# A change to a kernel

A Trainium2 kernel in raw Bass. Each change is traced through the code before it is run; then its result is given, and at the end why.

## The inputs

From the reference program:

~~~python
kernel_name = 'mk_adj_ffn_d1_adj_r2_af7ca8'
~~~

The reference program's inputs, by name, type and shape:

~~~text
x: float32 [16, 512, 128]
adj: int32 [16, 512, 512]
L0_gnn_W: float32 [128, 128]
L0_gnn_a: float32 [1, 256]
L0_ffn_Wr: float32 [128, 8]
L0_ffn_br: float32 [8]
L0_ffn_W1: float32 [8, 128, 256]
L0_ffn_b1: float32 [8, 256]
L0_ffn_W2: float32 [8, 256, 128]
L0_ffn_b2: float32 [8, 128]
L0_ffn_gamma: float32 [128]
L0_ffn_beta: float32 [128]
~~~

## The kernel

This version passes the check below. Parts that the changes do not touch are left out, as marked.

~~~python
from contextlib import ExitStack
import concourse.bass as bass
from concourse import mybir
F32 = mybir.dt.float32
BF16 = mybir.dt.bfloat16
I32 = mybir.dt.int32
U32 = mybir.dt.uint32
ALU = mybir.AluOpType
ACT = mybir.ActivationFunctionType
AX_X = mybir.AxisListType.X
P = 128
MASKED = float(2**53)
ALPHA = 0.2
LN_EPS = 1e-5
CAPACITY_FACTOR = 1.25
TOP_K = 2
def batch_at(half, n):
    h = half + n // 2
    return 2 * h + n % 2, h, n % 2
def gat_moe_kernel(nc, x, adj, gnn_w, gnn_a, w_router, b_router, w1, b1, w2, b2, gamma, beta, out):
    B, N, D = x.shape
    E, _, F = w1.shape
    T = N // P
    FC = F // P
    KC = TOP_K * FC
    WHX = D + 2
    BANK = 512
# ... lines 28 to 32 left out
    with ExitStack() as ctx:
        def sb(name, shape, dt=F32):
            return ctx.enter_context(nc.sbuf_tensor(name, shape, dt))
        def psum(name, shape, dt=F32):
            return ctx.enter_context(nc.psum_tensor(name, shape, dt))
        def sem(name):
            return ctx.enter_context(nc.semaphore(name))
# ... lines 40 to 43 left out
        ident = sb("ident", [P, P])
        ones = sb("ones", [P, P])
# ... lines 46 to 48 left out
        a_dst = sb("a_dst", [P, 1])
        a_dst_wide = sb("a_dst_wide", [P, P])
        wh_weights = sb("wh_weights", [P, D + 1])
        dst_weights = sb("dst_weights", [P, P])
        beta_less_one = sb("beta_less_one", [P, D])
# ... lines 54 to 88 left out
        rstd3 = [sb(f"rstd3_{i}", [P, T]) for i in range(2)]
        wr_sb = sb("wr_sb", [P, E])
        br_sb = sb("br_sb", [B, E])
        b1_sb = sb("b1_sb", [E, F])
        b2_sb = sb("b2_sb", [E, D])
        expert_iota = sb("expert_iota", [B, E])
        expert_col = sb("expert_col", [E, 1])
        r_logit = sb("r_logit", [B, E])
        r_scaled = sb("r_scaled", [B, E])
        r_exp = sb("r_exp", [B, E])
        r_weight = sb("r_weight", [B, E])
        r_scale = sb("r_scale", [B, E])
        r_s1 = sb("r_s1", [B, 4])
        r_s2 = sb("r_s2", [B, 4])
        top_val = sb("top_val", [B, 8])
        top_idx = sb("top_idx", [B, 8], U32)
        top_idxf = sb("top_idxf", [B, 8])
        top_w = sb("top_w", [B, 4])
        onehot = sb("onehot", [B, TOP_K, E])
        w_dense = sb("w_dense", [B, E])
        w_diag = sb("w_diag", [B, B, TOP_K])
        onehot_t = sb("onehot_t", [E, B, TOP_K])
        w_dense_t = sb("w_dense_t", [E, B])
        expert_row = sb("expert_row", [1, B * TOP_K], I32)
        gate_bc = sb("gate_bc", [P, B * TOP_K])
        b1_sel = sb("b1_sel", [P, FC, B * TOP_K])
        b2_mix = adj_sb[0][:].rearrange("p t n -> p (t n)").bitcast(F32).rearrange("p (b d) -> p b d", d=D)
        w1s = [sb(f"w1s{i}", [P, TOP_K, F]) for i in range(2)]
        w2r = [sb(f"w2r{i}", [P, TOP_K, FC, D]) for i in range(2)]
        w2s = [sb(f"w2s{i}", [P, TOP_K, FC, D]) for i in range(2)]
        hidden = [masked_dst, leaky]
# ... lines 120 to 123 left out
        tr_ps = banks[:, 0, :]
        dst_ps = banks[:, 1, :]
# ... lines 126 to 129 left out
        r2_ps = banks[:, 1, :]
# ... lines 131 to 135 left out
        s_gw = sem("gnn_weights_loaded")
        s_rw = sem("router_weights_loaded")
        s_gb = sem("gamma_beta_loaded")
        s_const = sem("pool_constants")
        s_ident = sem("identity_zeroed")
        s_dconst = sem("vector_constants")
        s_prep_ps = sem("gnn_weights_in_psum")
        s_prep = sem("gnn_weights_ready")
# ... lines 144 to 173 left out
        s_x2k = [sem("x2_kept0"), sem("x2_kept1")]
        s_rps = sem("router_psum")
        s_rdve = sem("router_vector")
        s_ract = sem("router_scalar")
        s_idx = sem("expert_row_ready")
        s_b2mix = sem("b2_mix_ready")
        s_w = [sem("expert_weights0"), sem("expert_weights1")]
        s_hid_ps = sem("hidden_in_psum")
        s_hid = sem("hidden_ready")
        s_w2 = sem("w2_scaled")
        s_x2b = sem("x2b_ready")
        s_y = sem("y_in_psum")
        s_z = sem("z_ready")
        s_bn3 = sem("bn3_stats")
        s_mv3 = sem("mean_var3")
        s_rstd3 = sem("rstd3_ready")
        s_zg = sem("zg_ready")
        s_o = sem("out_ready")
        s_store = [sem("out_stored0"), sem("out_stored1")]
        def pipeline(engine, step, first, last, lead, lag):
            lo = first + lead + (first + lead) % 2
            hi = last - lag + 1
            hi -= hi % 2
            for i in range(first, lo):
                step(0, i)
            with engine.Fori(lo // 2, hi // 2) as half:
                step(half, 0)
                step(half, 1)
            for i in range(hi, last + 1):
                step(0, i)
        def in_range(half, n):
            return not isinstance(half, int) or 0 <= 2 * half + n < B
        s_met = {e.engine: sem(f"waits_met_{name}") for name, e in
                 (("sync", nc.sync), ("gpsimd", nc.gpsimd), ("vector", nc.vector))}
        router_steps = {}
        FIRST, LAST = -2, B + 1
        LEAD, LAG = 6, 4
        def waits_met(engine):
            engine.sem_inc(s_met[engine.engine], 1)
        block = ctx.enter_context(nc.Block())
        @block.sync
        def _(sp):
            def load_x(half, n):
                b, h, par = batch_at(half, n)
                if not isinstance(half, int) or b >= 2:
                    sp.wait_ge(s_x[par], 16 * h)
                    waits_met(sp)
                sp.dma_start(x_all[:, b, :].rearrange("p (t d) -> p t d", t=T), x_dram[b]).then_inc(s_x[par], 16)
            def load_adj(half, n):
                b, h, par = batch_at(half, n)
                if not isinstance(half, int) or b >= 2:
                    sp.wait_ge(s_mask, b - 1)
                    waits_met(sp)
                sp.dma_start(adj_sb[par][:], adj_dram[b]).then_inc(s_adj[par], 16)
            load_x(0, 0)
            load_x(0, 1)
            sp.dma_start(gnn_w_sb[:], gnn_w).then_inc(s_gw, 16)
            sp.dma_start(a_src[:], gnn_a[0:1, 0:D].rearrange("a d -> d a")).then_inc(s_gw, 16)
            sp.dma_start(a_dst[:], gnn_a[0:1, D:2 * D].rearrange("a d -> d a")).then_inc(s_gw, 16)
            load_adj(0, 0)
            load_adj(0, 1)
            sp.dma_start(beta_less_one[:], beta.rearrange("(a d) -> a d", a=1).to_broadcast([P, D])).then_inc(s_gb, 16)
            sp.dma_start(gamma_bc[:], gamma.rearrange("(a d) -> a d", a=1).to_broadcast([P, D])).then_inc(s_gb, 16)
            sp.dma_start(wr_sb[:], w_router).then_inc(s_rw, 16)
            sp.dma_start(br_sb[:], b_router.rearrange("(a e) -> a e", a=1).to_broadcast([B, E])).then_inc(s_rw, 16)
            sp.dma_start(b1_sb[:], b1).then_inc(s_rw, 16)
            sp.dma_start(b2_sb[:], b2).then_inc(s_rw, 16)
            load_x(0, 2)
            load_x(0, 3)
            def step(half, n):
                if in_range(half, n + 2) and not (isinstance(half, int) and 2 * half + n + 2 < 2):
                    load_adj(half, n + 2)
                if in_range(half, n + 4) and not (isinstance(half, int) and 2 * half + n + 4 < 4):
                    load_x(half, n + 4)
                if in_range(half, n - 2):
                    b, h, par = batch_at(half, n - 2)
                    sp.wait_ge(s_x2, T * b + T)
                    sp.wait_ge(s_x1, 2 * b + 2)
                    waits_met(sp)
                    sp.dma_start(x_all[:, b, :], x2s[par][:]).then_inc(s_x2k[par], 16)
            pipeline(sp, step, FIRST, LAST, LEAD, LAG + 2)
            def load_experts(half, n):
                b, h, par = batch_at(half, n)
                e0 = sp.value_load(expert_row[0:1, bass.ds(b * TOP_K, 1)], min_val=0, max_val=E - 1)
                e1 = sp.value_load(expert_row[0:1, bass.ds(b * TOP_K + 1, 1)], min_val=0, max_val=E - 1)
                if not isinstance(half, int) or b >= 2:
                    sp.wait_ge(s_hid_ps, KC * (b - 1))
                    waits_met(sp)
                    sp.wait_ge(s_w2, TOP_K * (b - 1))
                    waits_met(sp)
                for k, e in enumerate((e0, e1)):
                    sp.dma_start(w1s[par][:, k, :], w1[e]).then_inc(s_w[par], 16)
                    sp.dma_start(w2r[par][:, k, :, :], w2[e].rearrange("(c p) d -> p c d", p=P)).then_inc(s_w[par], 16)
            sp.wait_ge(s_idx, 1)
            load_experts(0, 0)
            load_experts(0, 1)
            def step2(half, n):
                if in_range(half, n + 1) and not (isinstance(half, int) and 2 * half + n + 1 < 2):
                    load_experts(half, n + 1)
            pipeline(sp, step2, 0, B - 2, 4, 1)
        @block.gpsimd
        def _(pool):
            count = [0]
            nc.gpsimd.memset(ident[:], 0.0).then_inc(s_ident, 1)
            pool.wait_ge(s_ident, 1)
            nc.gpsimd.affine_select(out=ident[:], in_=ident[:], compare_op=ALU.not_equal, fill=1.0, base=0,
                                    pattern=[[-1, P]], channel_multiplier=1).then_inc(s_const, 1)
            nc.gpsimd.memset(minus_half[:], -0.5).then_inc(s_const, 1)
            nc.gpsimd.iota(expert_iota[:], pattern=[[1, E]], base=0, channel_multiplier=0,
                           allow_small_or_imprecise_dtypes=True).then_inc(s_const, 1)
            nc.gpsimd.iota(expert_col[:], pattern=[[1, 1]], base=0, channel_multiplier=1,
                           allow_small_or_imprecise_dtypes=True).then_inc(s_const, 1)
            pool.wait_ge(s_gb, 32)
            nc.gpsimd.tensor_scalar(beta_less_one[:], beta_less_one[:], -1.0, 1.0, ALU.add, ALU.mult).then_inc(s_const, 1)
            pool.wait_ge(s_const, 5)
            def norm1_scalars(half, n):
                b, h, par = batch_at(half, n)
                base = 3 * b
                if not isinstance(half, int) or b >= 1:
                    pool.wait_ge(s_rstd1, 2 * b)
                if not isinstance(half, int) or b >= 2:
                    pool.wait_ge(s_xn, T * (b - 1))
                pool.wait_ge(s_mv1, T * b + T)
                waits_met(pool)
                nc.gpsimd.tensor_scalar(veps1[:], mv1[par][:, :, 1], LN_EPS, 1.0, ALU.add, ALU.mult).then_inc(s_pch1, 1)
                pool.wait_ge(s_pch1, base + 1)
                nc.gpsimd.tensor_tensor(rstd1[par][:], veps1[:], minus_half[:], ALU.pow).then_inc(s_pch1, 1)
                pool.wait_ge(s_pch1, base + 2)
                nc.gpsimd.tensor_tensor(mr1[:], mv1[par][:, :, 0], rstd1[par][:], ALU.mult).then_inc(s_pch1, 1)
                pool.wait_ge(s_pch1, base + 3)
                waits_met(pool)
                nc.gpsimd.tensor_scalar(nb1[par][:], mr1[:], -1.0, 0.0, ALU.mult, ALU.add).then_inc(s_rstd1, 2)
            def norm2(half, n):
                b, h, par = batch_at(half, n)
                base = 3 * b
                if not isinstance(half, int) or b >= 1:
                    pool.wait_ge(s_x2, T * b)
                if not isinstance(half, int) or b >= 2:
                    pool.wait_ge(s_x2t_ps, b - 1)
                    pool.wait_ge(s_x2k[par], 16 * h)
                pool.wait_ge(s_mv2, T * b + T)
                waits_met(pool)
                nc.gpsimd.tensor_scalar(veps2[:], mv2[par][:, :, 1], LN_EPS, 1.0, ALU.add, ALU.mult).then_inc(s_pch2, 1)
                nc.gpsimd.tensor_scalar(nm2[:], mv2[par][:, :, 0], -1.0, 0.0, ALU.mult, ALU.add).then_inc(s_pch2, 1)
                pool.wait_ge(s_pch2, base + 2)
                nc.gpsimd.tensor_tensor(rstd2[:], veps2[:], minus_half[:], ALU.pow).then_inc(s_pch2, 1)
                pool.wait_ge(s_pch2, base + 3)
                waits_met(pool)
                for t in range(T):
                    tile = slice(t * D, (t + 1) * D)
                    nc.gpsimd.tensor_scalar(x2s[par][:, tile], x1s[par][:, tile], nm2[:, t:t + 1], rstd2[:, t:t + 1],
                                            ALU.add, ALU.mult).then_inc(s_x2, 1)
                nc.gpsimd.tensor_tensor(x1b_all[:, b, :].rearrange("p (t d) -> p t d", t=T),
                                        x1s[par][:].rearrange("p (t d) -> p t d", t=T),
                                        beta_less_one[:].unsqueeze(1).to_broadcast([P, T, D]), ALU.add).then_inc(s_x1b, 1)
            def step(half, n):
                if in_range(half, n - 2):
                    norm2(half, n - 2)
                if in_range(half, n + 2):
                    norm1_scalars(half, n + 2)
            pipeline(pool, step, FIRST, LAST, LEAD, LAG)
            def step2(half, n):
                if in_range(half, n):
                    b, h, par = batch_at(half, n)
                    if isinstance(half, int) and b == 0:
                        for q in range(2):
                            pool.wait_ge(s_x2k[q], 16 * (B // 2))
                        pool.wait_ge(s_b2mix, 1)
                    if not isinstance(half, int) or b >= 2:
                        pool.wait_ge(s_z, b - 1)
                    nc.gpsimd.tensor_tensor(x2b[par].rearrange("p (t d) -> p t d", t=T),
                                            x_all[:, b, :].rearrange("p (t d) -> p t d", t=T),
                                            b2_mix[:, b, :].unsqueeze(1).to_broadcast([P, T, D]), ALU.add).then_inc(s_x2b, 1)
                if in_range(half, n - 1):
                    b, h, par = batch_at(half, n - 1)
                    if not isinstance(half, int) or b >= 1:
                        pool.wait_ge(s_rstd3, b)
                    if not isinstance(half, int) or b >= 2:
                        pool.wait_ge(s_o, T * (b - 1))
                    pool.wait_ge(s_mv3, T * b + T)
                    waits_met(pool)
                    nc.gpsimd.tensor_scalar(veps3[:], mv3[par][:, :, 1], LN_EPS, 1.0, ALU.add, ALU.mult).then_inc(s_pch3, 1)
                    pool.wait_ge(s_pch3, b + 1)
                    nc.gpsimd.tensor_tensor(rstd3[par][:], veps3[:], minus_half[:], ALU.pow).then_inc(s_rstd3, 1)
            pipeline(pool, step2, 0, B, 4, 2)
        @block.vector
        def _(dve):
            nc.vector.memset(ones[:], 1.0).then_inc(s_dconst, 1)
            for i in range(2):
                nc.vector.memset(whx[i][:], 1.0).then_inc(s_dconst, 1)
            dve.wait_ge(s_gw, 48)
            nc.vector.tensor_copy(a_dst_wide[:], a_dst[:, 0:1].to_broadcast([P, P])).then_inc(s_dconst, 1)
            dve.wait_ge(s_prep_ps, 1)
            nc.vector.tensor_copy(wh_weights[:, 0:D + 1], tr_ps[:, 0:D + 1]).then_inc(s_prep, 1)
            nc.vector.tensor_copy(dst_weights[:], dst_ps[:, 0:P]).then_inc(s_prep, 1)
            def stats1(half, n):
                b, h, par = batch_at(half, n)
                dve.wait_ge(s_x[par], 16 * h + 16)
                if not isinstance(half, int) or b >= 1:
                    dve.wait_ge(s_mv1, T * b)
                if not isinstance(half, int) or b >= 2:
                    dve.wait_ge(s_rstd1, 2 * (b - 1))
                for t in range(T):
                    nc.vector.bn_stats(bn1[:, t, :], x_all[:, b, t * D:(t + 1) * D]).then_inc(s_bn1, 1)
            def aggregate1(half, n):
                b, h, par = batch_at(half, n)
                dve.wait_ge(s_bn1, T * b + T)
                waits_met(dve)
                for t in range(T):
                    nc.vector.bn_aggr(mv1[par][:, t, :], bn1[:, t, :]).then_inc(s_mv1, 1)
            def make_mask(half, n):
                b, h, par = batch_at(half, n)
                dve.wait_ge(s_adj[par], 16 * h + 16)
                if not isinstance(half, int) or b >= 1:
                    dve.wait_ge(s_md, T * b)
                nc.vector.tensor_scalar(mask[:].rearrange("p t (c k) -> p t c k", c=T),
                                        adj_sb[par][:].rearrange("p t (k c) -> p t c k", c=T),
                                        0.0, -MASKED, ALU.is_le, ALU.mult).then_inc(s_mask, 1)
            def masked_max(half, n):
                b, h, par = batch_at(half, n)
# ... lines 394 to 404 left out
            def shifts(half, n):
# ... lines 406 to 408 left out
                dve.wait_ge(s_md, T * b + T)
                nc.vector.tensor_tensor(z_max[:], src, dst_max[:], ALU.add).then_inc(s_dch, 1)
                dve.wait_ge(s_dch, 4 * b + 1)
                nc.vector.scalar_tensor_tensor(out=row_max[:], in0=z_max[:], scalar=ALPHA, in1=z_max[:],
                                               op0=ALU.mult, op1=ALU.max).then_inc(s_dch, 1)
                dve.wait_ge(s_dch, 4 * b + 2)
                nc.vector.tensor_tensor(shift_pos[:], src, row_max[:], ALU.subtract).then_inc(s_dch, 1)
                nc.vector.scalar_tensor_tensor(out=shift_neg[:], in0=src, scalar=ALPHA, in1=row_max[:],
                                               op0=ALU.mult, op1=ALU.subtract).then_inc(s_dch, 1)
            def logits(half, n):
                b, h, par = batch_at(half, n)
                dve.wait_ge(s_dch, 4 * b + 4)
                for t in range(T):
                    dve.wait_ge(s_leaky, T * b + t + 1)
                    if not isinstance(half, int) or b >= 1:
                        dve.wait_ge(s_lt, T * (b - 1) + t + 1)
                    nc.vector.scalar_tensor_tensor(out=logit[:, t, :], in0=masked_dst[:, t, :],
                                                   scalar=shift_pos[:, t:t + 1], in1=leaky[:, t, :],
                                                   op0=ALU.add, op1=ALU.max).then_inc(s_logit, 1)
            def normalize(half, n):
                b, h, par = batch_at(half, n)
                dve.wait_ge(s_av, T * b + T)
                if not isinstance(half, int) or b >= 1:
                    dve.wait_ge(s_hatt, 2 * b)
                    dve.wait_ge(s_hexp, b)
                    dve.wait_ge(s_x1, 2 * b)
                nc.vector.reciprocal(inv_sum[:], av_ps[:, :, D]).then_inc(s_hatt, 1)
                dve.wait_ge(s_hatt, 2 * b + 1)
                nc.vector.tensor_tensor(h_att[:], av_ps[:, :, 0:D], inv_sum[:].unsqueeze(2).to_broadcast([P, T, D]),
                                        ALU.mult).then_inc(s_hatt, 1)
            def residual1(half, n):
                b, h, par = batch_at(half, n)
                dve.wait_ge(s_hatt, 2 * b + 2)
                nc.vector.scalar_tensor_tensor(out=x1_part[:], in0=h_att[:].rearrange("p t d -> p (t d)"), scalar=0.0,
                                               in1=x_all[:, b, :], op0=ALU.max, op1=ALU.add).then_inc(s_x1, 1)
                dve.wait_ge(s_hexp, b + 1)
                dve.wait_ge(s_x1, 2 * b + 1)
                if not isinstance(half, int) or b >= 2:
                    dve.wait_ge(s_x1b, b - 1)
                    dve.wait_ge(s_bn2, T * (b - 1))
                nc.vector.scalar_tensor_tensor(out=x1s[par][:], in0=h_exp[:], scalar=1.0, in1=x1_part[:],
                                               op0=ALU.min, op1=ALU.add).then_inc(s_x1, 1)
            def stats2(half, n):
                b, h, par = batch_at(half, n)
                dve.wait_ge(s_x1, 2 * b + 2)
                if not isinstance(half, int) or b >= 1:
                    dve.wait_ge(s_mv2, T * b)
                if not isinstance(half, int) or b >= 2:
                    dve.wait_ge(s_x2, T * (b - 1))
                for t in range(T):
                    nc.vector.bn_stats(bn2[:, t, :], x1s[par][:, t * D:(t + 1) * D]).then_inc(s_bn2, 1)
            def aggregate2(half, n):
                b, h, par = batch_at(half, n)
                dve.wait_ge(s_bn2, T * b + T)
                waits_met(dve)
                for t in range(T):
                    nc.vector.bn_aggr(mv2[par][:, t, :], bn2[:, t, :]).then_inc(s_mv2, 1)
# ... lines 466 to 485 left out
            rc = [0]
            def link(ins):
                rc[0] += 1
                ins.then_inc(s_rdve, 1)
                dve.wait_ge(s_rdve, rc[0])
            def row_softmax(src, dst, s, n_act):
                link(nc.vector.reduce_max(s[:, 0:1], src, AX_X))
                link(nc.vector.tensor_scalar(s[:, 1:2], s[:, 0:1], -1.0, None, ALU.mult))
                dve.wait_ge(s_ract, n_act)
                link(nc.vector.reduce_sum(s[:, 2:3], r_exp[:], AX_X))
                link(nc.vector.reciprocal(s[:, 3:4], s[:, 2:3]))
                link(nc.vector.tensor_scalar(dst, r_exp[:], s[:, 3:4], None, ALU.mult))
            dve.wait_ge(s_rw, 64)
            dve.wait_ge(s_rps, 1)
            link(nc.vector.scalar_tensor_tensor(out=r_logit[:], in0=r_ps[0:B, 0:E], scalar=1.0 / N, in1=br_sb[:],
                                                op0=ALU.mult, op1=ALU.add))
            row_softmax(r_logit[:], r_weight[:], r_s1, 1)
            dve.wait_ge(s_rps, 2)
            link(nc.vector.tensor_scalar(r_scale[:], r2_ps[0:B, 0:E], float(N), None, ALU.mult))
            link(nc.vector.reciprocal(r_scale[:], r_scale[:]))
            link(nc.vector.tensor_scalar(r_scale[:], r_scale[:], capacity, 1.0, ALU.mult, ALU.min))
            link(nc.vector.tensor_tensor(r_scaled[:], r_weight[:], r_scale[:], ALU.mult))
            row_softmax(r_scaled[:], r_weight[:], r_s2, 2)
            link(nc.vector.max(top_val[:], r_weight[:]))
            link(nc.vector.max_index(top_idx[:], top_val[:], r_weight[:]))
            link(nc.vector.tensor_copy(top_idxf[:], top_idx[:]))
            link(nc.vector.tensor_tensor(top_w[:, 0:1], top_val[:, 1:2], top_val[:, 0:1], ALU.subtract))
            dve.wait_ge(s_ract, 3)
            link(nc.vector.tensor_scalar(top_w[:, 0:1], top_w[:, 1:2], 1.0, None, ALU.add))
            link(nc.vector.reciprocal(top_w[:, 2:3], top_w[:, 0:1]))
            link(nc.vector.tensor_tensor(top_w[:, 3:4], top_w[:, 2:3], top_w[:, 1:2], ALU.mult))
            for k in range(TOP_K):
                link(nc.vector.tensor_scalar(onehot[:, k, :], expert_iota[:], top_idxf[:, k:k + 1], None, ALU.is_equal))
                link(nc.vector.tensor_scalar(w_diag[:, :, k], ident[0:B, 0:B], top_w[:, 2 + k:3 + k], None, ALU.mult))
            link(nc.vector.tensor_scalar(w_dense[:], onehot[:, 0, :], top_w[:, 2:3], None, ALU.mult))
            link(nc.vector.scalar_tensor_tensor(out=w_dense[:], in0=onehot[:, 1, :], scalar=top_w[:, 3:4],
                                                in1=w_dense[:], op0=ALU.mult, op1=ALU.add))
            router_ready = rc[0]
            dve.wait_ge(s_rps, 3)
            for k in range(TOP_K):
                link(nc.vector.tensor_copy(onehot_t[:, :, k], r_ps[0:E, 16 * k:16 * k + B]))
            link(nc.vector.tensor_copy(w_dense_t[:], r_ps[0:E, 32:32 + B]))
            link(nc.vector.tensor_copy(gate_bc[:], r_ps[:, 64:64 + B * TOP_K]))
            transposed = rc[0]
            dve.wait_ge(s_rps, 4)
            nc.vector.tensor_copy(expert_row[:], r2_ps[0:1, 0:B * TOP_K]).then_inc(s_idx, 1)
            link(nc.vector.tensor_copy(b1_sel[:], r2_ps[:, 64:64 + FC * B * TOP_K].rearrange("p (c n) -> p c n", c=FC)))
            router_steps["ready"], router_steps["transposed"], router_steps["selected"] = router_ready, transposed, rc[0]
            dve.wait_ge(s_rps, 5)
            nc.vector.tensor_copy(b2_mix[:], b2_ps).then_inc(s_b2mix, 1)
            def scale_w2(half, n):
                b, h, par = batch_at(half, n)
                dve.wait_ge(s_w[par], 64 * h + 64)
                if not isinstance(half, int) or b >= 2:
                    dve.wait_ge(s_y, b - 1)
                for k in range(TOP_K):
                    nc.vector.tensor_scalar(w2s[par][:, k], w2r[par][:, k], gate_bc[:, bass.ds(b * TOP_K + k, 1)], None,
                                            ALU.mult).then_inc(s_w2, 1)
            def stats3(half, n):
                b, h, par = batch_at(half, n)
                dve.wait_ge(s_y, b + 1)
                dve.wait_ge(s_x2b, b + 1)
                if not isinstance(half, int) or b >= 2:
                    dve.wait_ge(s_zg, T * (b - 1))
                nc.vector.tensor_tensor(zs[par], y_ps[par], x2b[par], ALU.add).then_inc(s_z, 1)
                dve.wait_ge(s_z, b + 1)
                if not isinstance(half, int) or b >= 1:
                    dve.wait_ge(s_mv3, T * b)
                if not isinstance(half, int) or b >= 2:
                    dve.wait_ge(s_rstd3, b - 1)
                for t in range(T):
                    nc.vector.bn_stats(bn3[:, t, :], zs[par][:, t * D:(t + 1) * D]).then_inc(s_bn3, 1)
                dve.wait_ge(s_bn3, T * b + T)
                waits_met(dve)
                for t in range(T):
                    nc.vector.bn_aggr(mv3[par][:, t, :], bn3[:, t, :]).then_inc(s_mv3, 1)
            def finish(half, n):
                b, h, par = batch_at(half, n)
                if not isinstance(half, int) or b >= 1:
                    dve.wait_ge(s_o, T * b)
                for t in range(T):
                    tile = slice(t * D, (t + 1) * D)
                    nc.vector.scalar_tensor_tensor(out=zg[:, tile], in0=zs[par][:, tile], scalar=mv3[par][:, t, 0:1],
                                                   in1=gamma_bc[:], op0=ALU.subtract, op1=ALU.mult).then_inc(s_zg, 1)
                dve.wait_ge(s_rstd3, b + 1)
                if not isinstance(half, int) or b >= 2:
                    dve.wait_ge(s_store[par], 16 * h)
                for t in range(T):
                    tile = slice(t * D, (t + 1) * D)
                    dve.wait_ge(s_zg, T * b + t + 1)
                    nc.vector.scalar_tensor_tensor(out=out_sb[par][:, tile], in0=zg[:, tile],
                                                   scalar=rstd3[par][:, t:t + 1],
                                                   in1=x1b_all[:, b, t * D:(t + 1) * D], op0=ALU.mult,
                                                   op1=ALU.add).then_inc(s_o, 1)
            dve.wait_ge(s_gb, 32)
            dve.wait_ge(s_x1b, B)
            def step2(half, n):
                if in_range(half, n):
                    scale_w2(half, n)
                    stats3(half, n)
                if in_range(half, n - 1):
                    finish(half, n - 1)
            pipeline(dve, step2, 0, B, 4, 2)
        @block.scalar
        def _(act):
            def norm1(half, n):
                b, h, par = batch_at(half, n)
                act.wait_ge(s_rstd1, 2 * b + 2)
                if not isinstance(half, int) or b >= 1:
                    act.wait_ge(s_xt_ps, b)
                for t in range(T):
                    nc.scalar.activation(xn[:, t, :], x_all[:, b, t * D:(t + 1) * D], ACT.Identity,
                                         bias=nb1[par][:, t:t + 1], scale=rstd1[par][:, t:t + 1]).then_inc(s_xn, 1)
            def copy_xnt(half, n):
                b, h, par = batch_at(half, n)
                act.wait_ge(s_xt_ps, b + 1)
                if not isinstance(half, int) or b >= 1:
                    act.wait_ge(s_dst, b)
                nc.scalar.copy(xnt[:], tr_ps).then_inc(s_xt, 1)
            def copy_wh(half, n):
                b, h, par = batch_at(half, n)
                act.wait_ge(s_wh_ps, b + 1)
                if isinstance(half, int) and b < 2:
                    act.wait_ge(s_dconst, 3)
                if not isinstance(half, int) or b >= 2:
                    act.wait_ge(s_av, T * (b - 1))
                    act.wait_ge(s_dch, 4 * (b - 1))
                nc.scalar.copy(whx[par][:, :, 0:D + 1], wh_ps[:, :, 0:D + 1]).then_inc(s_wh, 1)
            def leaky_part(half, n):
                b, h, par = batch_at(half, n)
                act.wait_ge(s_dch, 4 * b + 4)
                if not isinstance(half, int) or b >= 1:
                    act.wait_ge(s_logit, T * b)
                for t in range(T):
                    nc.scalar.activation(leaky[:, t, :], masked_dst[:, t, :], ACT.Identity,
                                         bias=shift_neg[:, t:t + 1], scale=ALPHA).then_inc(s_leaky, 1)
            def exp_h(half, n):
                b, h, par = batch_at(half, n)
                act.wait_ge(s_hatt, 2 * b + 2)
                if not isinstance(half, int) or b >= 1:
                    act.wait_ge(s_x1, 2 * b)
                nc.scalar.activation(h_exp[:], h_att[:].rearrange("p t d -> p (t d)"), ACT.Exp).then_inc(s_hexp, 1)
            def probs(half, n):
                b, h, par = batch_at(half, n)
                for t in range(T):
                    act.wait_ge(s_lt, T * b + t + 1)
                    if not isinstance(half, int) or b >= 1:
                        act.wait_ge(s_av, T * (b - 1) + t + 1)
                    nc.scalar.activation(prob_t[:, t, :], lt_ps[t % 2], ACT.Exp).then_inc(s_prob, 1)
            def copy_x2t(half, n):
                b, h, par = batch_at(half, n)
                act.wait_ge(s_x2t_ps, b + 1)
                nc.scalar.activation(x2t_all[:, b, :], tr_ps, ACT.Copy,
                                     accum_out=x2_sum[:, bass.ds(b, 1)]).then_inc(s_x2t, 1)
            def step(half, n):
# ... lines 641 to 651 left out
                if in_range(half, n - 2):
                    copy_x2t(half, n - 2)
            pipeline(act, step, FIRST, LAST, LEAD, LAG)
            act.wait_ge(s_rdve, 3)
            nc.scalar.activation(r_exp[:], r_logit[:], ACT.Exp, bias=r_s1[:, 1:2]).then_inc(s_ract, 1)
            act.wait_ge(s_rdve, 12)
            nc.scalar.activation(r_exp[:], r_scaled[:], ACT.Exp, bias=r_s2[:, 1:2]).then_inc(s_ract, 1)
            act.wait_ge(s_rdve, 19)
            nc.scalar.activation(top_w[:, 1:2], top_w[:, 0:1], ACT.Exp).then_inc(s_ract, 1)
            act.wait_ge(s_rdve, router_steps["selected"])
            def step2(half, n):
                if in_range(half, n):
                    b, h, par = batch_at(half, n)
                    if not isinstance(half, int) or b >= 2:
                        act.wait_ge(s_y, b - 1)
                    for kc in range(KC):
                        k, c = kc // FC, kc % FC
                        act.wait_ge(s_hid_ps, KC * b + kc + 1)
                        nc.scalar.activation(hidden[par][:, kc, :], hid_ps[kc], ACT.Gelu,
                                             bias=b1_sel[:, c, bass.ds(b * TOP_K + k, 1)]).then_inc(s_hid, 1)
                if in_range(half, n - 2):
                    b, h, par = batch_at(half, n - 2)
                    act.wait_ge(s_o, T * b + T)
                    act.dma_start(out_dram[b], out_sb[par].rearrange("p (t d) -> p t d", t=T)).then_inc(s_store[par], 16)
            pipeline(act, step2, 0, B + 1, 4, 2)
            for par in range(2):
                act.wait_ge(s_store[par], 16 * (B // 2))
        @block.tensor
        def _(pe):
            pe.wait_ge(s_const, 1)
            pe.wait_ge(s_gw, 48)
            pe.wait_ge(s_dconst, 4)
            nc.tensor.transpose(tr_ps[:, 1:D + 1], gnn_w_sb[:], ident[:])
            nc.tensor.matmul(tr_ps[:, 0:1], gnn_w_sb[:], a_src[:], start=True, stop=True)
            nc.tensor.matmul(dst_ps[:, 0:P], gnn_w_sb[:], a_dst_wide[:], start=True, stop=True).then_inc(s_prep_ps, 1)
            pe.wait_ge(s_prep, 2)
            def transpose_xn(half, n):
                b, h, par = batch_at(half, n)
                if in_range(half, n - 4):
                    pe.wait_ge(s_x2t, b - 3)
                if not isinstance(half, int) or b >= 1:
                    pe.wait_ge(s_xt, b)
                for t in range(T):
                    pe.wait_ge(s_xn, T * b + t + 1)
                    last = nc.tensor.transpose(tr_ps[:, t * P:(t + 1) * P], xn[:, t, :], ident[:])
                last.then_inc(s_xt_ps, 1)
            def project(half, n):
                b, h, par = batch_at(half, n)
                pe.wait_ge(s_xt, b + 1)
                if not isinstance(half, int) or b >= 1:
                    pe.wait_ge(s_wh, b)
                for t in range(T):
                    last = nc.tensor.matmul(wh_ps[:, t, 0:D + 1], xnt[:, t * P:(t + 1) * P], wh_weights[:],
                                            start=True, stop=True)
                last.then_inc(s_wh_ps, 1)
                if not isinstance(half, int) or b >= 1:
                    pe.wait_ge(s_md, T * b)
                nc.tensor.matmul(dst_ps, dst_weights[:], xnt[:], start=True, stop=True).then_inc(s_dst, 1)
            def transpose_x2(half, n):
                b, h, par = batch_at(half, n)
                pe.wait_ge(s_x2, T * b + T)
                if in_range(half, n + 3):
                    pe.wait_ge(s_xt, b + 4)
                elif isinstance(half, int):
                    pe.wait_ge(s_xt, B)
                if not isinstance(half, int) or b >= 1:
                    pe.wait_ge(s_x2t, b)
                for t in range(T):
                    last = nc.tensor.transpose(tr_ps[:, t * P:(t + 1) * P], x2s[par][:, t * D:(t + 1) * D], ident[:])
                last.then_inc(s_x2t_ps, 1)
            def transpose_logits(half, n, t):
                b, h, par = batch_at(half, n)
                pe.wait_ge(s_logit, T * b + t + 1)
                if not isinstance(half, int) or T * b + t >= 2:
                    pe.wait_ge(s_prob, T * b + t - 1)
                for c in range(T):
                    last = nc.tensor.transpose(lt_ps[t % 2][:, c * P:(c + 1) * P], logit[:, t, c * P:(c + 1) * P],
                                               ident[:])
                last.then_inc(s_lt, 1)
            def attend(half, n, t):
                b, h, par = batch_at(half, n)
                pe.wait_ge(s_prob, T * b + t + 1)
                if t == 0:
                    pe.wait_ge(s_wh, b + 1)
                    if not isinstance(half, int) or b >= 1:
                        pe.wait_ge(s_hatt, 2 * b)
                for c in range(T):
                    last = nc.tensor.matmul(av_ps[:, t, 0:D + 1], prob_t[:, t, c * P:(c + 1) * P],
                                            whx[par][:, c, 1:WHX], start=(c == 0), stop=(c == T - 1))
                last.then_inc(s_av, 1)
# ... lines 742 to 754 left out
            pipeline(pe, step, FIRST, LAST, LEAD, LAG)
            pe.wait_ge(s_x2t, B)
            pe.wait_ge(s_rw, 64)
            nc.tensor.matmul(r_ps[0:B, 0:E], x2_sum[:], wr_sb[:], start=True, stop=True).then_inc(s_rps, 1)
            pe.wait_ge(s_rdve, 6)
            nc.tensor.matmul(r2_ps[0:B, 0:E], ones[0:B, 0:B], r_weight[:], start=True, stop=True).then_inc(s_rps, 1)
            pe.wait_ge(s_rdve, router_steps["ready"])
            for k in range(TOP_K):
                nc.tensor.transpose(r_ps[0:E, 16 * k:16 * k + B], onehot[:, k, :], ident[0:B, 0:B])
            nc.tensor.transpose(r_ps[0:E, 32:32 + B], w_dense[:], ident[0:B, 0:B])
            nc.tensor.matmul(r_ps[:, 64:64 + B * TOP_K], ones[0:B, :], w_diag[:].rearrange("b c k -> b (c k)"),
                             start=True, stop=True).then_inc(s_rps, 1)
            pe.wait_ge(s_rdve, router_steps["transposed"])
            oh = onehot_t[:].rearrange("e b k -> e (b k)")
            nc.tensor.matmul(r2_ps[0:1, 0:B * TOP_K], expert_col[:], oh, start=True, stop=True)
            for c in range(FC):
                last = nc.tensor.matmul(r2_ps[:, 64 + c * B * TOP_K:64 + (c + 1) * B * TOP_K],
                                        b1_sb[:, c * P:(c + 1) * P], oh, start=True, stop=True)
            last.then_inc(s_rps, 1)
            pe.wait_ge(s_hatt, 2 * B)
            for b in range(B):
                last = nc.tensor.matmul(b2_ps[:, b, :], w_dense_t[:, b:b + 1].to_broadcast([E, P]), b2_sb[:],
                                        start=True, stop=True)
            last.then_inc(s_rps, 1)
            pe.wait_ge(s_rdve, router_steps["selected"])
            pe.wait_ge(s_b2mix, 1)
            def hidden_part(half, n):
                b, h, par = batch_at(half, n)
                pe.wait_ge(s_w[par], 64 * h + 64)
                for kc in range(KC):
                    k, c = kc // FC, kc % FC
                    if not isinstance(half, int) or b >= 1:
                        pe.wait_ge(s_hid, KC * (b - 1) + kc + 1)
                    nc.tensor.matmul(hid_ps[kc], w1s[par][:, k, c * P:(c + 1) * P], x2t_all[:, b, :],
                                     start=True, stop=True).then_inc(s_hid_ps, 1)
            def out_part(half, n):
                b, h, par = batch_at(half, n)
                pe.wait_ge(s_hid, KC * b + KC)
                pe.wait_ge(s_w2, TOP_K * b + TOP_K)
                if not isinstance(half, int) or b >= 2:
                    pe.wait_ge(s_z, b - 1)
                for t in range(T):
                    for kc in range(KC):
                        last = nc.tensor.matmul(y_ps[par][:, t * D:(t + 1) * D], hidden[par][:, kc, t * P:(t + 1) * P],
                                                w2s[par][:, kc // FC, kc % FC, :], start=(kc == 0), stop=(kc == KC - 1))
                last.then_inc(s_y, 1)
            hidden_part(0, 0)
            def step2(half, n):
                if in_range(half, n + 1):
                    hidden_part(half, n + 1)
                if in_range(half, n):
                    out_part(half, n)
            pipeline(pe, step2, 0, B - 1, 4, 2)
_INS = ['x', 'adj', 'L0_gnn_W', 'L0_gnn_a', 'L0_ffn_Wr', 'L0_ffn_br', 'L0_ffn_W1', 'L0_ffn_b1', 'L0_ffn_W2', 'L0_ffn_b2',
        'L0_ffn_gamma', 'L0_ffn_beta']
_OUTS = [((16, 512, 128), 'float32')]
def kernel(**inputs):
# ... lines 812 to 817 left out
    for name in _INS:
        a = _np.ascontiguousarray(inputs[name])
        arrays[f"in_{name}_dram"] = a
        args.append(nc.dram_tensor(f"in_{name}_dram", a.shape, _mybir.dt.from_np(a.dtype), kind="ExternalInput").ap())
    for i, (shape, dtype) in enumerate(_OUTS):
        dt = _mybir.dt.from_np(_np.dtype(dtype))
        args.append(nc.dram_tensor(f"out_{i}_dram", shape, dt, kind="ExternalOutput").ap())
# ... lines 825 to 828 left out
~~~

## The check

Each version is built for the chip and then run in the instruction-level simulator with its race detector on. The run must end, and the outputs must be finite and agree with the reference within bounds. A version can fail by a data race, a semaphore race, a deadlock, NaN or inf, wrong values, a read of memory that it has not written, or a refusal by the build. The simulator fills memory that was never written with NaN and refuses most reads of bytes that still belong to an earlier tile. The race detector takes semaphore waits and drains, with what follows from them, as order. Queue order serves between TensorE's matmuls and transposes, except in the row-tile case below; on another engine it does not order a compute instruction's write after an earlier compute instruction's read, whatever the distance. It also counts as data races, when nothing orders them, two engines on one PSUM bank and 32-partition quadrant, reads included; two matmuls from different row tiles of one tiling mode into one bank and quadrant; and two Pool instructions in which different Q7 cores both read or both write the same 16 partitions, the cores being counted from each operand's start partition. A wait on an engine's compute instruction covers its earlier compute instructions. Most reads of SBUF or PSUM bytes last written under another tensor's name are refused, padding included.

## Change 1, to the kernel above

~~~diff
--- before.py
+++ after.py
@@ -92,7 +92,6 @@
         b1_sb = sb("b1_sb", [E, F])
         b2_sb = sb("b2_sb", [E, D])
         expert_iota = sb("expert_iota", [B, E])
-        expert_col = sb("expert_col", [E, 1])
         r_logit = sb("r_logit", [B, E])
         r_scaled = sb("r_scaled", [B, E])
         r_exp = sb("r_exp", [B, E])
@@ -107,6 +106,7 @@
         onehot = sb("onehot", [B, TOP_K, E])
         w_dense = sb("w_dense", [B, E])
         w_diag = sb("w_diag", [B, B, TOP_K])
+        idx_diag = sb("idx_diag", [B, B, TOP_K])
         onehot_t = sb("onehot_t", [E, B, TOP_K])
         w_dense_t = sb("w_dense_t", [E, B])
         expert_row = sb("expert_row", [1, B * TOP_K], I32)
@@ -177,7 +177,8 @@
         s_ract = sem("router_scalar")
         s_idx = sem("expert_row_ready")
         s_b2mix = sem("b2_mix_ready")
-        s_w = [sem("expert_weights0"), sem("expert_weights1")]
+        s_w1 = [sem("w1_loaded0"), sem("w1_loaded1")]
+        s_w2r = [sem("w2_loaded0"), sem("w2_loaded1")]
         s_hid_ps = sem("hidden_in_psum")
         s_hid = sem("hidden_ready")
         s_w2 = sem("w2_scaled")
@@ -226,11 +227,11 @@
                     waits_met(sp)
                 sp.dma_start(adj_sb[par][:], adj_dram[b]).then_inc(s_adj[par], 16)
             load_x(0, 0)
-            load_x(0, 1)
             sp.dma_start(gnn_w_sb[:], gnn_w).then_inc(s_gw, 16)
             sp.dma_start(a_src[:], gnn_a[0:1, 0:D].rearrange("a d -> d a")).then_inc(s_gw, 16)
             sp.dma_start(a_dst[:], gnn_a[0:1, D:2 * D].rearrange("a d -> d a")).then_inc(s_gw, 16)
             load_adj(0, 0)
+            load_x(0, 1)
             load_adj(0, 1)
             sp.dma_start(beta_less_one[:], beta.rearrange("(a d) -> a d", a=1).to_broadcast([P, D])).then_inc(s_gb, 16)
             sp.dma_start(gamma_bc[:], gamma.rearrange("(a d) -> a d", a=1).to_broadcast([P, D])).then_inc(s_gb, 16)
@@ -259,11 +260,13 @@
                 if not isinstance(half, int) or b >= 2:
                     sp.wait_ge(s_hid_ps, KC * (b - 1))
                     waits_met(sp)
+                for k, e in enumerate((e0, e1)):
+                    sp.dma_start(w1s[par][:, k, :], w1[e]).then_inc(s_w1[par], 16)
+                if not isinstance(half, int) or b >= 2:
                     sp.wait_ge(s_w2, TOP_K * (b - 1))
                     waits_met(sp)
                 for k, e in enumerate((e0, e1)):
-                    sp.dma_start(w1s[par][:, k, :], w1[e]).then_inc(s_w[par], 16)
-                    sp.dma_start(w2r[par][:, k, :, :], w2[e].rearrange("(c p) d -> p c d", p=P)).then_inc(s_w[par], 16)
+                    sp.dma_start(w2r[par][:, k, :, :], w2[e].rearrange("(c p) d -> p c d", p=P)).then_inc(s_w2r[par], 16)
             sp.wait_ge(s_idx, 1)
             load_experts(0, 0)
             load_experts(0, 1)
@@ -281,11 +284,7 @@
             nc.gpsimd.memset(minus_half[:], -0.5).then_inc(s_const, 1)
             nc.gpsimd.iota(expert_iota[:], pattern=[[1, E]], base=0, channel_multiplier=0,
                            allow_small_or_imprecise_dtypes=True).then_inc(s_const, 1)
-            nc.gpsimd.iota(expert_col[:], pattern=[[1, 1]], base=0, channel_multiplier=1,
-                           allow_small_or_imprecise_dtypes=True).then_inc(s_const, 1)
-            pool.wait_ge(s_gb, 32)
-            nc.gpsimd.tensor_scalar(beta_less_one[:], beta_less_one[:], -1.0, 1.0, ALU.add, ALU.mult).then_inc(s_const, 1)
-            pool.wait_ge(s_const, 5)
+            pool.wait_ge(s_const, 3)
             def norm1_scalars(half, n):
                 b, h, par = batch_at(half, n)
                 base = 3 * b
@@ -306,6 +305,11 @@
             def norm2(half, n):
                 b, h, par = batch_at(half, n)
                 base = 3 * b
+                if isinstance(half, int) and b == 0:
+                    pool.wait_ge(s_gb, 32)
+                    nc.gpsimd.tensor_scalar(beta_less_one[:], beta_less_one[:], -1.0, 1.0, ALU.add,
+                                            ALU.mult).then_inc(s_const, 1)
+                    pool.wait_ge(s_const, 4)
                 if not isinstance(half, int) or b >= 1:
                     pool.wait_ge(s_x2, T * b)
                 if not isinstance(half, int) or b >= 2:
@@ -361,11 +365,6 @@
             nc.vector.memset(ones[:], 1.0).then_inc(s_dconst, 1)
             for i in range(2):
                 nc.vector.memset(whx[i][:], 1.0).then_inc(s_dconst, 1)
-            dve.wait_ge(s_gw, 48)
-            nc.vector.tensor_copy(a_dst_wide[:], a_dst[:, 0:1].to_broadcast([P, P])).then_inc(s_dconst, 1)
-            dve.wait_ge(s_prep_ps, 1)
-            nc.vector.tensor_copy(wh_weights[:, 0:D + 1], tr_ps[:, 0:D + 1]).then_inc(s_prep, 1)
-            nc.vector.tensor_copy(dst_weights[:], dst_ps[:, 0:P]).then_inc(s_prep, 1)
             def stats1(half, n):
                 b, h, par = batch_at(half, n)
                 dve.wait_ge(s_x[par], 16 * h + 16)
@@ -509,7 +508,12 @@
             link(nc.vector.max(top_val[:], r_weight[:]))
             link(nc.vector.max_index(top_idx[:], top_val[:], r_weight[:]))
             link(nc.vector.tensor_copy(top_idxf[:], top_idx[:]))
+            for k in range(TOP_K):
+                link(nc.vector.tensor_scalar(idx_diag[:, :, k], ident[0:B, 0:B], top_idxf[:, k:k + 1], None, ALU.mult))
+            router_steps["indexed"] = rc[0]
             link(nc.vector.tensor_tensor(top_w[:, 0:1], top_val[:, 1:2], top_val[:, 0:1], ALU.subtract))
+            dve.wait_ge(s_rps, 3)
+            nc.vector.tensor_copy(expert_row[:], r2_ps[0:1, 0:B * TOP_K]).then_inc(s_idx, 1)
             dve.wait_ge(s_ract, 3)
             link(nc.vector.tensor_scalar(top_w[:, 0:1], top_w[:, 1:2], 1.0, None, ALU.add))
             link(nc.vector.reciprocal(top_w[:, 2:3], top_w[:, 0:1]))
@@ -521,21 +525,20 @@
             link(nc.vector.scalar_tensor_tensor(out=w_dense[:], in0=onehot[:, 1, :], scalar=top_w[:, 3:4],
                                                 in1=w_dense[:], op0=ALU.mult, op1=ALU.add))
             router_ready = rc[0]
-            dve.wait_ge(s_rps, 3)
+            dve.wait_ge(s_rps, 4)
             for k in range(TOP_K):
                 link(nc.vector.tensor_copy(onehot_t[:, :, k], r_ps[0:E, 16 * k:16 * k + B]))
             link(nc.vector.tensor_copy(w_dense_t[:], r_ps[0:E, 32:32 + B]))
             link(nc.vector.tensor_copy(gate_bc[:], r_ps[:, 64:64 + B * TOP_K]))
             transposed = rc[0]
-            dve.wait_ge(s_rps, 4)
-            nc.vector.tensor_copy(expert_row[:], r2_ps[0:1, 0:B * TOP_K]).then_inc(s_idx, 1)
+            dve.wait_ge(s_rps, 5)
             link(nc.vector.tensor_copy(b1_sel[:], r2_ps[:, 64:64 + FC * B * TOP_K].rearrange("p (c n) -> p c n", c=FC)))
             router_steps["ready"], router_steps["transposed"], router_steps["selected"] = router_ready, transposed, rc[0]
-            dve.wait_ge(s_rps, 5)
+            dve.wait_ge(s_rps, 6)
             nc.vector.tensor_copy(b2_mix[:], b2_ps).then_inc(s_b2mix, 1)
             def scale_w2(half, n):
                 b, h, par = batch_at(half, n)
-                dve.wait_ge(s_w[par], 64 * h + 64)
+                dve.wait_ge(s_w2r[par], 32 * h + 32)
                 if not isinstance(half, int) or b >= 2:
                     dve.wait_ge(s_y, b - 1)
                 for k in range(TOP_K):
@@ -580,14 +583,21 @@
             dve.wait_ge(s_gb, 32)
             dve.wait_ge(s_x1b, B)
             def step2(half, n):
-                if in_range(half, n):
-                    scale_w2(half, n)
-                    stats3(half, n)
+                if in_range(half, n + 1):
+                    scale_w2(half, n + 1)
                 if in_range(half, n - 1):
                     finish(half, n - 1)
+                if in_range(half, n):
+                    stats3(half, n)
+            scale_w2(0, 0)
             pipeline(dve, step2, 0, B, 4, 2)
         @block.scalar
         def _(act):
+            act.wait_ge(s_gw, 48)
+            nc.scalar.copy(a_dst_wide[:], a_dst[:, 0:1].to_broadcast([P, P])).then_inc(s_prep, 1)
+            act.wait_ge(s_prep_ps, 1)
+            nc.scalar.copy(wh_weights[:, 0:D + 1], tr_ps[:, 0:D + 1]).then_inc(s_prep, 1)
+            nc.scalar.copy(dst_weights[:], dst_ps[:, 0:P]).then_inc(s_prep, 1)
             def norm1(half, n):
                 b, h, par = batch_at(half, n)
                 act.wait_ge(s_rstd1, 2 * b + 2)
@@ -656,8 +666,10 @@
             nc.scalar.activation(r_exp[:], r_logit[:], ACT.Exp, bias=r_s1[:, 1:2]).then_inc(s_ract, 1)
             act.wait_ge(s_rdve, 12)
             nc.scalar.activation(r_exp[:], r_scaled[:], ACT.Exp, bias=r_s2[:, 1:2]).then_inc(s_ract, 1)
-            act.wait_ge(s_rdve, 19)
+            act.wait_ge(s_rdve, router_steps["indexed"] + 1)
             nc.scalar.activation(top_w[:, 1:2], top_w[:, 0:1], ACT.Exp).then_inc(s_ract, 1)
+            act.wait_ge(s_ract, 3)
+            nc.scalar.activation(r_exp[:], r_logit[:], ACT.Gelu).then_inc(s_ract, 1)
             act.wait_ge(s_rdve, router_steps["selected"])
             def step2(half, n):
                 if in_range(half, n):
@@ -680,11 +692,11 @@
         def _(pe):
             pe.wait_ge(s_const, 1)
             pe.wait_ge(s_gw, 48)
-            pe.wait_ge(s_dconst, 4)
+            pe.wait_ge(s_prep, 1)
             nc.tensor.transpose(tr_ps[:, 1:D + 1], gnn_w_sb[:], ident[:])
             nc.tensor.matmul(tr_ps[:, 0:1], gnn_w_sb[:], a_src[:], start=True, stop=True)
             nc.tensor.matmul(dst_ps[:, 0:P], gnn_w_sb[:], a_dst_wide[:], start=True, stop=True).then_inc(s_prep_ps, 1)
-            pe.wait_ge(s_prep, 2)
+            pe.wait_ge(s_prep, 3)
             def transpose_xn(half, n):
                 b, h, par = batch_at(half, n)
                 if in_range(half, n - 4):
@@ -758,6 +770,9 @@
             nc.tensor.matmul(r_ps[0:B, 0:E], x2_sum[:], wr_sb[:], start=True, stop=True).then_inc(s_rps, 1)
             pe.wait_ge(s_rdve, 6)
             nc.tensor.matmul(r2_ps[0:B, 0:E], ones[0:B, 0:B], r_weight[:], start=True, stop=True).then_inc(s_rps, 1)
+            pe.wait_ge(s_rdve, router_steps["indexed"])
+            nc.tensor.matmul(r2_ps[0:1, 0:B * TOP_K], ones[0:B, 0:1], idx_diag[:].rearrange("b c k -> b (c k)"),
+                             start=True, stop=True).then_inc(s_rps, 1)
             pe.wait_ge(s_rdve, router_steps["ready"])
             for k in range(TOP_K):
                 nc.tensor.transpose(r_ps[0:E, 16 * k:16 * k + B], onehot[:, k, :], ident[0:B, 0:B])
@@ -766,7 +781,6 @@
                              start=True, stop=True).then_inc(s_rps, 1)
             pe.wait_ge(s_rdve, router_steps["transposed"])
             oh = onehot_t[:].rearrange("e b k -> e (b k)")
-            nc.tensor.matmul(r2_ps[0:1, 0:B * TOP_K], expert_col[:], oh, start=True, stop=True)
             for c in range(FC):
                 last = nc.tensor.matmul(r2_ps[:, 64 + c * B * TOP_K:64 + (c + 1) * B * TOP_K],
                                         b1_sb[:, c * P:(c + 1) * P], oh, start=True, stop=True)
@@ -777,10 +791,9 @@
                                         start=True, stop=True)
             last.then_inc(s_rps, 1)
             pe.wait_ge(s_rdve, router_steps["selected"])
-            pe.wait_ge(s_b2mix, 1)
             def hidden_part(half, n):
                 b, h, par = batch_at(half, n)
-                pe.wait_ge(s_w[par], 64 * h + 64)
+                pe.wait_ge(s_w1[par], 32 * h + 32)
                 for kc in range(KC):
                     k, c = kc // FC, kc % FC
                     if not isinstance(half, int) or b >= 1:
@@ -791,6 +804,8 @@
                 b, h, par = batch_at(half, n)
                 pe.wait_ge(s_hid, KC * b + KC)
                 pe.wait_ge(s_w2, TOP_K * b + TOP_K)
+                if isinstance(half, int) and b == 0:
+                    pe.wait_ge(s_b2mix, 1)
                 if not isinstance(half, int) or b >= 2:
                     pe.wait_ge(s_z, b - 1)
                 for t in range(T):
~~~

### Trace

1. The hunks in order.
 - `expert_col` is removed and `idx_diag` [B, B, TOP_K] added.
 - `s_w` is split into `s_w1[2]` and `s_w2r[2]`.
 - SP: `load_x(0, 1)` moves after `load_adj(0, 0)`. `load_experts` issues both w1 loads, then waits on `s_w2`, then issues both w2 loads.
 - Pool: one iota is gone, `s_const` is waited to 3, and the `beta_less_one` update moves into `norm2` at b = 0.
 - DVE: the weight preparation is removed. `idx_diag` and an early `expert_row` copy are added, `s_rps` counts move, and `step2` becomes scale_w2(n+1), finish(n-1), stats3(n).
 - ACT: it takes the weight preparation (`s_prep`), waits on "indexed"+1, and gains a Gelu into `r_exp`.
 - PE: `s_prep` waits at 1 and 3, a new matmul into `r2_ps`, the `expert_col` matmul removed, and `s_b2mix` waited in `out_part` at b = 0.

2. Expert loads: can the split counters be met by the wrong loads? Each batch adds 32 to `s_w1[par]` and 32 to `s_w2r[par]`. PE waits `32 * h + 32` on the first and DVE the same on the second. Load b = 2 issues w1 after `s_hid_ps >= KC`, so PE is past its wait for batch 0. It issues w2 after `s_w2 >= 2`, so `scale_w2(0)` is past its own. Load b = 15 (h = 7) waits `KC*14` and 28, which are batch 13's counts. The same waits protect the `w1s` and `w2r` overwrites. Closed.

3. Pool constants: affine_select, memset and iota give `s_const` 3. `norm2(0, 0)` runs from `step(0, 2)`, an unrolled trip. It waits `s_gb` 32, updates `beta_less_one`, and waits `s_const` 4 before any `x1b_all` write. The former fifth increment belonged to `expert_col`. Closed.

4. Preparation on ACT: copy 1 writes `a_dst_wide` after `s_gw` 48. PE waits `s_prep` 1, which only copy 1 can give, because copies 2 and 3 stand behind `s_prep_ps`. PE then waits `s_prep` 3 before it reads `wh_weights` or `dst_weights`. `s_dconst` still reaches 3 from the three memsets, as `copy_wh` requires. ACT may read PSUM and write SBUF. Closed.

5. Router counts on `s_rdve`: logits 1, first softmax 2 to 6, scale 7 to 10, second softmax 11 to 15, max 16, max_index 17, copy 18, `idx_diag` 19 and 20. So "indexed" is 20 and the subtraction is 21, and ACT waits 21. The vector block is written before the scalar and tensor blocks, so the dictionary entry exists. `s_rps` now runs: logits 1, column sums 2, indices 3, transposes 4, b1 5, b2 6. DVE waits 3, 4, 5 and 6 in those places.

6. Does the new matmul give the indices, and is its bank free? Stationary `ones[0:B, 0:1]` against `idx_diag` sums B rows, of which only row b is nonzero in column (b, k). The result is idx[b, k], in one partition and 32 columns. PE waits 20, past DVE's `r2_ps` read at 7. The `expert_row` copy carries `s_idx` rather than `s_rdve`. Later linked DVE instructions follow it, and PE waits "transposed" before it writes `r2_ps` again, so that copy is covered. Closed.

7. Added Gelu: it overwrites `r_exp`, whose last DVE reads are 13 and 15. ACT has waited 21. `act.wait_ge(s_ract, 3)` orders it after the earlier ACT writes. No wait asks for a fourth count. Closed.

8. `s_b2mix` moved behind the hidden matmuls: is `hid_ps` apart from `b2_ps`? The lines defining both are left out, so nothing is concluded. For `y_ps`, `out_part(0, 0)` still waits `s_b2mix` 1 before its first write.

9. DVE order, deadlock: at step n, `scale_w2(n+1)` waits `s_y >= n`, which is `out_part(n-1)`. That needs `s_w2 >= 2n`, met by scales 0 to n-1, and z from n-3. `finish(n-1)` needs Pool's rstd3(n-1), which follows `stats3(n-1)` of the previous step. `stats3(n)` needs y(n), whose scale ran one step earlier. No cycle appears. The loop covers i = 4 to 13, and the tail reaches `scale_w2(15)` at i = 14.

10. DVE order, data: `finish(n-1)` reads `scalar=mv3[par][:, t, 0:1]`. The writer is `nc.vector.bn_aggr(mv3[par][:, t, :], bn3[:, t, :]).then_inc(s_mv3, 1)` in `stats3(n-1)`. Which wait stands between them?
 - In the old order, step 1 was scale, `stats3(1)`, `finish(0)`. `stats3(1)` held `dve.wait_ge(s_mv3, T * b)` with T*1 = 4, covering batch 0.
 - For the last batch, `finish(15)` waited `s_o` 60, given by `finish(14)`. That stood after `stats3(15)` in the queue, so it covered those aggregates.

11. In the new order, step 0 ends with `stats3(0)`, whose last instructions are the four bn_aggr. Step 1 then runs `scale_w2(2)`, which waits `s_w2r[0] >= 64` and `s_y >= 1`. The load behind that count waited `s_hid_ps >= KC` and `s_w2 >= 2`, both possible before `stats3(0)`. `s_y` 1 is itself an input of `stats3(0)`. Then `finish(0)` has no `s_o` wait because b = 0, and its first instruction reads `mv3[0]`. `dve.wait_ge(s_rstd3, b + 1)`, which would imply `s_mv3` 4, comes only after the four `zg` instructions. Nothing waited on implies batch 0's aggregates.

12. Does a middle or last trip recover it? At step 8, `finish(7)` waits `s_o >= 28`, from `finish(6)`. That ran in step 7 before `stats3(7)`, so it no longer covers those aggregates. `s_y >= 8` in `scale_w2(9)` is `out_part(7)`, again earlier than `stats3(7)`. At step 16, with no scale in between, `finish(15)` directly follows the aggregates of `stats3(15)`. Its `s_o` 60 comes from `finish(14)`, issued before them. The gap holds on every trip.

13. Might the DVE queue serve as order here? The check takes waits and drains as order, with queue order serving between TensorE's matmuls and transposes, except in the row-tile case. The Trainium skill's Vector engine page warns that the per-instruction DRAIN does not make a same-engine read-after-write safe. It measured a `[P,1]` statistic read stale as the next instruction's scalar operand. It adds that one intervening instruction removed the staleness on the chip. Here others intervene, but that is no semaphore wait.

14. The remaining `stats3` hazards after the swap: overwriting `zs` and `mv3` waits `s_zg >= T*(b-1)` and `s_rstd3 >= b-1`, which cover `finish(b-2)` and Pool's reads. `bn3` reuse waits `s_mv3 >= T*b`. These close.

15. Ranking: the unordered write and read of `mv3` between `stats3(b)` and `finish(b)` is present on every schedule and first met at b = 0. No deadlock, count error or wrong formula was found beside it. The forecast is a data race on `mv3`. The remaining doubt is whether the detector lets queue order carry a read after a write several Vector instructions earlier.

Verdict before the run: it fails with a data race (chance of passing: 14 in 100).

### Result

The version failed with a data race.

~~~text
RaceCondition: Single-core race (core 0)
READ(mv3_0) without proper synchronization with prior op WRITE(mv3_0) which is DVE instruction #642, but this READ is only synchronized with DVE instructions through #641.
Prior Instruction I-1830 : DVE BNStatsAggregate out=[dt.float32@mv3_0_set:[[8, 128], [1, 2]]] in=[dt.float32@bn3_set:[[24, 128], [1, 6]]]  update:S[mean_var3]++1
Current Instruction I-1838 : DVE TensorScalarPtr out=[dt.float32@prob_t_set+1024:[[2048, 128], [1, 128]]] in=[dt.float32@logit_set+1024:[[2048, 128], [1, 128]], dt.float32@mv3_0_set:[[8, 128], [1, 1]], dt.float32@gamma_bc_set:[[128, 128], [1, 128]]] op0=AluOpType.subtract reverse0=False op1=AluOpType.mult reverse1=False apply_transpose=False is_tensor_scalar_addr=False is_scalar_tensor_tensor=True is_tensor_tensor_scan=False negate_second_output=False  update:S[zg_ready]++1
~~~

## Trying a fix

Step 11 of the trace found this fault: DVE instruction #642, prior I-1830, is the t = 0 `bn_aggr` of `stats3(0)` into `mv3_0`, and I-1838 is the first `zg` read in `finish(0)`. Order reaches only #641. A wait on `s_mv3` must precede that read.

~~~diff
--- before.py
+++ after.py
@@ -567,4 +567,5 @@
                 if not isinstance(half, int) or b >= 1:
                     dve.wait_ge(s_o, T * b)
+                dve.wait_ge(s_mv3, T * b + T)
                 for t in range(T):
                     tile = slice(t * D, (t + 1) * D)
~~~

The count `T * b + T` is reached exactly when the four aggregates of `stats3(b)` have finished, so every `zg` read in `finish(b)` is ordered, in the unrolled trips and in the loop. Those aggregates stand earlier in the same queue, so no deadlock arises, and later increments of `s_mv3` follow the wait. The remaining risk is a later race hidden by this one, likely only in buffers whose definitions are left out. Chance of passing: 88 in 100.

The patched version passed the check.

The passing run confirms that a wait on `s_mv3` before the `zg` loop satisfies the check, though the patched version was not run on a chip. It cures the fault: the count ends with the aggregates that `finish(b)` reads, and the reordered steps stay. `zg` may no longer start while those aggregates finish. Moving `dve.wait_ge(s_rstd3, b + 1)` above that loop would also order the read, through Pool, but would also make it wait for Pool's two instructions.

## Why change 1 failed

The check's rule decides: outside TensorE, queue order is no synchronization between two compute instructions, so the read needs a semaphore wait, or a drain, that implies the write. Before the swap the neighbouring batch's stage supplied it, as step 10 shows.

Harm on a chip is unclear. The Trainium skill's Vector engine page says DRAIN does not make such a read safe, yet one intervening Vector instruction removed the measured staleness, and at least three intervene here.

The trace in hindsight. Steps 10 to 12 decided it: they name the write and the read of `mv3`, show what ordered them before the swap, and find the gap on every trip.

One detail of step 3 is false: the fifth of the old `s_const` increments was that of `beta_less_one`, and `expert_col` gave the fourth. The new total of 4 and the step's conclusion stand.

Step 8 rested on left-out lines for `hid_ps` and `b2_ps` and concluded nothing. The patched version keeps that part of the change and passes, so the check found no conflict there. The doubt closing step 15 is settled: the detector does not let queue order carry this read, even with several Vector instructions between. The run of the patched version showed no second fault.

To carry over. When two stages on the queue of an engine other than TensorE are swapped, list for each value that one writes and the other reads which semaphore wait or drain covered it before. That wait may have stood in the neighbouring batch's stage, as `s_mv3` did here, and it moves away with the swap.
